# A change to a kernel

A Trainium2 kernel in raw Bass. Each change is traced through the code before it is run; then its result is given, and at the end why.

## The inputs

From the reference program:

~~~python
kernel_name = 'mk_flamingo_gated_d1_seqx_r2_a7fab2'
~~~

The reference program's inputs, by name, type and shape:

~~~text
x: float32 [2, 2048, 512]
ctx_1024: float32 [2, 128, 512]
g_xattn: float32 [1]
g_ffn: float32 [1]
L0_xattn_w_q: float32 [512, 512]
L0_xattn_b_q: float32 [512]
L0_xattn_w_k: float32 [512, 512]
L0_xattn_b_k: float32 [512]
L0_xattn_w_v: float32 [512, 512]
L0_xattn_b_v: float32 [512]
L0_xattn_w_o: float32 [512, 512]
L0_xattn_b_o: float32 [512]
L0_ffn_router_w: float32 [16, 512]
L0_ffn_router_b: float32 [16]
L0_ffn_w1: float32 [16, 512, 2048]
L0_ffn_b1: float32 [16, 2048]
L0_ffn_w2: float32 [16, 2048, 512]
L0_ffn_b2: float32 [16, 512]
~~~

## The kernel

This version passes the check below. Parts that the changes do not touch are left out, as marked.

~~~python
import concourse.bass as bass
from concourse import mybir
from contextlib import ExitStack
F32 = mybir.dt.float32
F32R = mybir.dt.float32r
I32 = mybir.dt.int32
U32 = mybir.dt.uint32
ALU = mybir.AluOpType
ACT = mybir.ActivationFunctionType
AX = mybir.AxisListType
P = 128
D = 512
DC = D // P
H = 16
DH = D // H
HQ = P // DH
KEYS = 128
BATCH = 2
SEQ = 2048
TOK = BATCH * SEQ
GT = 512
TPG = GT // P
G = TOK // GT
GPB = SEQ // GT
NHALF = 2 * TPG
HH = H // 2
SCALE = DH ** -0.5
EPS = 1e-5
E = 16
F = 2048
FU = F // P
CAP = -(-5 * TOK * 2 // (4 * E))
ST = CAP // P
UPL = 2
PAIRS = FU // UPL
NRAW = 4
TABLE = (E + 1) * CAP
assert CAP % P == 0
SLOTS = [
# ... lines 40 to 48 left out
PREP_USES = 6
ITERATIONS = G + 2
LOOP = (2, G - 1)
def uses_of(g):
    def there(u):
        return not isinstance(g, int) or 0 <= g - u[2] < G
    return [u for slot in SLOTS for u in slot if there(u)]
ALL_USES = sum(len(slot) for slot in SLOTS)
LOOP_BASE = PREP_USES + sum(len(uses_of(g)) for g in range(-1, LOOP[0]))
class Work:
    def __init__(self, g):
        self.order = [u[:2] for u in uses_of(g)]
        if isinstance(g, int):
            self.base = PREP_USES + sum(len(uses_of(i)) for i in range(-1, g))
            self.parity = self.base % 2
        else:
            self.base = (g - LOOP[0]) * ALL_USES + LOOP_BASE
            self.parity = LOOP_BASE % 2
        self.g = g
    def has(self, lag):
        return not isinstance(self.g, int) or 0 <= self.g - lag < G
    def bank(self, *use):
        return (self.parity + self.order.index(use)) % 2
    def count(self, *use):
        return self.base + self.order.index(use) + 1
    def count_before(self, *use):
        if isinstance(self.g, int):
            return Work(self.g - 1).count(*use)
        return self.count(*use) - ALL_USES
    def slot(self, j):
        return [u for u in SLOTS[j] if self.has(u[2])]
class Steps:
    def __init__(self, eng, sem):
        self.eng, self.sem, self.base, self.n = eng, sem, 0, 0
    def link(self, ins):
        self.n += 1
        ins.then_inc(self.sem, 1)
        self.eng.wait_ge(self.sem, self.base + self.n)
    def enter(self, base):
        self.base, self.n = base, 0
LINKS_PREP = 2
LINKS_NORM = 14
LINKS_CHOOSE = 4
LINKS_PLACE = 26
def links_of(g):
    def has(lag):
        return not isinstance(g, int) or 0 <= g - lag < G
    return (has(0) * NHALF + has(-1) * LINKS_NORM + has(1) * 2 * LINKS_NORM
            + has(2) * (LINKS_CHOOSE + LINKS_PLACE))
def build(nc, x, ctxT, gx, gf, wqT, bq, wkT, bk, wvT, bv, woT, bo, rwT, rb, w1, b1, w2, b2, out):
    xn_dram = nc.dram_tensor("xn_rows", [TOK + CAP, D], F32, kind="Internal").ap()
    table = nc.dram_tensor("slot_table", [TABLE + 2 * TOK, 2], I32, kind="Internal").ap()
    ctx = ExitStack()
    with ctx:
        def sem(name):
            return ctx.enter_context(nc.semaphore(name))
        psum = ctx.enter_context(nc.psum_tensor("banks", [P, 8, 512], F32))
        def wbank(b):
            return psum[:, 4 + b, :]
        ident = ctx.enter_context(nc.sbuf_tensor("ident", [P, P], F32))
        tgx = ctx.enter_context(nc.sbuf_tensor("tanh_gx", [P, 1], F32))
        tgf = ctx.enter_context(nc.sbuf_tensor("tanh_gf", [P, 1], F32))
        b1_sb = ctx.enter_context(nc.sbuf_tensor("b1_cols", [P, E * FU], F32))
        with ExitStack() as one:
            def sb(name, shape, dt=F32):
                return one.enter_context(nc.sbuf_tensor(name, shape, dt))
# ... lines 115 to 118 left out
            iota_e = sb("iota_e", [P, E])
# ... lines 120 to 122 left out
            tok_f = sb("tok_f", [P, TPG])
            trash_f = sb("trash_f", [P, 2, TPG])
# ... lines 125 to 135 left out
            v_all = sb("v_all", [P, BATCH * D])
            v_cur = sb("v_cur", [P, D])
            x_sb = sb("x_sb", [P, TPG, D])
            xr = sb("xr", [P, TPG, D])
# ... lines 140 to 148 left out
            x2 = sb("x2", [P, 2, D])
            xn2 = sb("xn2", [P, 2, D])
            x2T = sb("x2T", [P, DC, GT])
            stats = sb("stats", [P, TPG, 6])
# ... lines 153 to 157 left out
            nmax = sb("nmax", [P, 2, HH])
# ... lines 159 to 161 left out
            logits = sb("logits", [P, TPG, E])
            top = sb("top", [P, TPG, 8])
            topi = sb("topi", [P, TPG, 8], U32)
            topf = sb("topf", [P, 2, TPG])
            onehot = sb("onehot", [P, 2, TPG, E])
            chosen = sb("chosen", [P, TPG, E])
            run = sb("running_base", [P, TPG + 1, E])
            counts = sb("counts", [P, 2, TPG, E])
            pos = sb("pos", [P, TPG, E])
            prod = sb("prod", [P, 2, TPG, E])
            pk = sb("pk", [P, 2, TPG])
            kept = sb("kept", [P, 2, TPG])
            part = sb("part", [P, 2, TPG])
            dest_f = sb("dest_f", [P, 2, TPG])
            dest = sb("dest", [P, 2, TPG], I32)
            entry = sb("entry", [P, 2, TPG, 2], I32)
            vdiff = sb("vdiff", [P, TPG])
            gexp = sb("gexp", [P, TPG])
            gk = sb("gk", [P, 2, TPG])
            den = sb("den", [P, TPG])
# ... lines 182 to 184 left out
        with ExitStack() as two:
            def sb(name, shape, dt=F32):
                return two.enter_context(nc.sbuf_tensor(name, shape, dt))
# ... lines 188 to 214 left out
        x_loaded = sem("x_loaded")
        xr_loaded = sem("xr_loaded")
        xr_ready = sem("xr_ready")
        dve_step = sem("dve_step")
        xn_ready = sem("xn_ready")
        work_filled = sem("work_filled")
        work_drained = sem("work_drained")
# ... lines 222 to 231 left out
        v_ready = sem("v_ready")
        xn2_ready = sem("xn2_ready")
        x2_stored = [sem(f"x2_stored{i}") for i in range(2)]
        xn2_stored = [sem(f"xn2_stored{i}") for i in range(2)]
        chosen_ready = sem("chosen_ready")
        vdiff_ready = sem("vdiff_ready")
        gexp_done = sem("gexp_done")
        entry_ready = sem("entry_ready")
        scattered = sem("scattered")
        entry_free = sem("entry_free")
# ... lines 242 to 262 left out
        passed = sem("passed")
        b1_taken = sem("b1_taken")
        def wait_apart(eng, s, value):
            eng.wait_ge(s, value)
            eng.sem_inc(passed, 1)
        def first_wait(eng, s, value):
            if not isinstance(value, int) or value > 0:
                eng.wait_ge(s, value)
        def rows_of(t, g):
            return t[bass.ds(g * GT, GT), :].rearrange("(t p) n -> p t n", p=P)
        block = ctx.enter_context(nc.Block())
        @block.sync
        def _(sp):
# ... lines 276 to 290 left out
            for i in range(ST):
                rows = slice(TOK + i * P, TOK + (i + 1) * P)
                sp.dma_start(xn_dram[rows, :], x2[:, 0, :]).then_inc(init_stored, 16)
                sp.dma_start(out[rows, :], x2[:, 0, :]).then_inc(init_stored, 16)
            def loads_and_stores(g):
                w = Work(g)
                if w.has(-1):
                    sp.wait_ge(xn_ready, TPG * g + TPG)
                    sp.dma_start(x_sb[:], rows_of(x, g + 1)).then_inc(x_loaded, 16)
                if w.has(1):
                    for t in range(TPG):
                        rows = bass.ds((g - 1) * GT + t * P, P)
                        sp.wait_ge(work_drained, w.count("O", t))
                        sp.dma_start(out[rows, :], x2[:, t % 2, :]).then_inc(x2_stored[t % 2], 16)
                        if t % 2:
                            for u in (t - 1, t):
                                rows = bass.ds((g - 1) * GT + u * P, P)
                                sp.wait_ge(xn2_ready, (g - 1) * TPG + u + 1)
                                sp.dma_start(xn_dram[rows, :], xn2[:, u % 2, :])\
                                    .then_inc(xn2_stored[u % 2], 16)
                    for i in range(2):
                        sp.wait_ge(x2_stored[i], g * (16 * TPG // 2))
                        sp.wait_ge(xn2_stored[i], g * (16 * TPG // 2))
                    if w.has(0):
                        sp.dma_start(xr[:], rows_of(x, g)).then_inc(xr_loaded, 16)
            for g in range(LOOP[0]):
                loads_and_stores(g)
# ... lines 318 to 362 left out
            def add_bo(g):
                pool.wait_ge(xr_loaded, 16 * g + 16)
                pool.tensor_tensor(xr[:], xr[:], bo_sb[:, None, :].broadcast_to([P, TPG, D]), ALU.add)\
                    .then_inc(xr_ready, 1)
            def scatter(g, t):
                wait_apart(pool, entry_ready, g + 1)
                for k in range(2):
                    pool.indirect_dma_start(
                        out=table[:, :], out_offset=bass.IndirectOffsetOnAxis(ap=dest[:, k, t:t + 1], axis=0),
                        in_=entry[:, k, t, :], in_offset=None).then_inc(scattered, 16)
            def softmax_norm(g, j):
                pool.wait_ge(rinv_ready, NHALF * g + j + 1)
                pool.tensor_tensor(prob[:, j % 2], prob[:, j % 2],
                                   rinv[:, j % 2, :, None].broadcast_to([P, HH, KEYS]), ALU.mult)\
                    .then_inc(prob_ready, 1)
            def step(g):
                w = Work(g)
                for j in range(NHALF):
                    if j >= 1 and w.has(0):
                        softmax_norm(g, j - 1)
                    if j == 0 and w.has(1):
                        softmax_norm(g - 1, NHALF - 1)
                        add_bo(g - 1)
                    if j >= TPG and w.has(2):
                        scatter(g - 2, j - TPG)
                if w.has(2):
                    pool.wait_ge(scattered, (g - 1) * (16 * 2 * TPG))
                    pool.sem_inc(entry_free, 1)
# ... lines 391 to 403 left out
            def load_table(e):
                pool.dma_start(tab_next[:], table[bass.ds(e * CAP, CAP), :].rearrange("(p i) w -> p i w", i=ST))\
                    .then_inc(tab_loaded, 16)
            def gather(e):
                wait_apart(pool, tab_loaded, 16 * e + 16)
                for i in range(ST):
                    pool.indirect_dma_start(
                        out=xg[:, i, :], out_offset=None, in_=xn_dram[:, :],
                        in_offset=bass.IndirectOffsetOnAxis(ap=tab_next[:, i, 0:1], axis=0))\
                        .then_inc(gathered[i], 16)
# ... lines 414 to 444 left out
            def x_hi(w, t):
                act.wait_ge(work_filled, w.count("xT", t))
                act.activation(xnT_h[:, :, t * P:(t + 1) * P],
                               wbank(w.bank("xT", t)).rearrange("p (c n) -> p c n", c=DC), ACT.Copy)\
                    .then_inc(xT_hi, 1)
            def query_hi(w, c):
                act.wait_ge(work_filled, w.count("q", c))
                act.activation(qT_h[:, c, :], wbank(w.bank("q", c)), ACT.Identity,
                               bias=bq_sb[:, c:c + 1]).then_inc(q_hi, 1)
# ... lines 454 to 462 left out
            def take_pT(g, j):
                act.wait_ge(pT_filled, NHALF * g + j + 1)
                h0, t = (j // TPG) * HH, j % TPG
                act.activation(probT[:, h0:h0 + HH, t * P:(t + 1) * P],
                               psum[:, 6:8, :].rearrange("p a (h n) -> p (a h) n", h=HQ), ACT.Copy)\
                    .then_inc(pT_taken, 1)
            def step(g):
                w = Work(g)
                for j in range(NHALF):
                    for kind, i, _ in w.slot(j):
                        if kind == "xT":
                            x_hi(w, i)
                        elif kind == "q":
                            query_hi(w, i)
                        elif kind == "pv":
                            act.wait_ge(work_filled, w.count("pv", i))
                            act.activation(oT_h[:, i, :], wbank(w.bank("pv", i)), ACT.Copy).then_inc(o_hi, 1)
                        elif kind == "rt":
                            act.wait_ge(vdiff_ready, g - 1)
                            act.activation(gexp[:], vdiff[:], ACT.Exp).then_inc(gexp_done, 1)
                    if j < 2 and w.has(1):
                        take_pT(g - 1, NHALF - 2 + j)
                    if j >= 2 and w.has(0):
                        take_pT(g, j - 2)
                    if w.has(0):
                        exps(g, j)
# ... lines 489 to 511 left out
            def rows_hi(e, i):
                act.wait_ge(xg_turned, e * ST + i + 1)
                act.activation(xT_h[:, :, i * P:(i + 1) * P],
                               psum[:, 5 + i % 3, :].rearrange("p (c n) -> p c n", c=DC), ACT.Copy)\
                    .then_inc(xg_hi, 1)
# ... lines 517 to 549 left out
            def take(w, use):
                pe.wait_ge(work_drained, w.count(*use) - 2)
                return wbank(w.bank(*use))
# ... lines 553 to 567 left out
            def turn_x(w, g, t):
                pe.wait_ge(xn_ready, TPG * g + t + 1)
                dst = take(w, ("xT", t))
                for c in range(DC):
                    ins = pe.transpose(dst[:, c * P:(c + 1) * P], xn[:, t % 2, c * P:(c + 1) * P], ident[:])
                ins.then_inc(work_filled, 1)
# ... lines 574 to 619 left out
            def turn_x2(w, g, t):
                pe.wait_ge(xn2_ready, TPG * g + t + 1)
                dst = take(w, ("x2T", t))
                for c in range(DC):
                    ins = pe.transpose(dst[:, c * P:(c + 1) * P], xn2[:, t % 2, c * P:(c + 1) * P], ident[:])
                ins.then_inc(work_filled, 1)
# ... lines 626 to 633 left out
            def count_chosen(w, g):
                pe.wait_ge(chosen_ready, g + 1)
                dst = take(w, ("rt", 0))
                m = chosen[:].rearrange("p t e -> p (t e)")
                pe.matmul(dst[:, 0:TPG * E], before[:], m, start=True, stop=True)
                pe.matmul(dst[:, TPG * E:2 * TPG * E], ones[:], m, start=True, stop=True).then_inc(work_filled, 1)
            def step(g):
                w = Work(g)
                for j in range(NHALF):
                    for kind, i, lag in w.slot(j):
                        if kind == "O":
                            project(w, i)
                        elif kind == "x2T":
                            turn_x2(w, g - lag, i)
                        elif kind == "lg":
                            route_logits(w)
                        elif kind == "xT":
                            turn_x(w, g + 1, i)
                        elif kind == "q":
                            query(w, i)
                        elif kind == "pv":
                            context(w, g - lag, i)
                        elif kind == "rt":
                            count_chosen(w, g - 2)
                    if j < 2 and w.has(1):
                        turn_probs(g - 1, NHALF - 2 + j)
                    if j >= 2 and w.has(0):
                        turn_probs(g, j - 2)
                    if w.has(0):
                        scores(w, g, j)
# ... lines 664 to 728 left out
        def _(dve):
            steps = Steps(dve, dve_step)
            link = steps.link
            def f32(ap):
                return ap.bitcast(F32)
# ... lines 734 to 757 left out
            dve.wait_ge(w_hi, DC + 2)
            dve.tensor_tensor(wq_l[:], raw_w[0], f32(wq_h[:]), ALU.subtract).then_inc(kbd_ready, 1)
            dve.tensor_tensor(wo_l[:], raw_w[3], f32(wo_h[:]), ALU.subtract).then_inc(kbd_ready, 1)
            dve.wait_ge(tanh_done, 2)
            dve.tensor_scalar(bo_sb[:], bo_sb[:], tgx[:, 0:1], None, ALU.mult).then_inc(bo_ready, 1)
            assert steps.n == LINKS_PREP, steps.n
            steps.enter(LINKS_PREP)
            def norm_stats(src, t0, n, to):
                a, b = t0, t0 + n
                mv, rs = to
                for t in range(a, b):
                    ins = dve.bn_stats(stats[:, t, :], src(t))
                link(ins)
                dve.sem_inc(passed, 1)
                for t in range(a, b):
                    ins = dve.bn_aggr(mv[:, t, :], stats[:, t, :])
                link(ins)
                link(dve.tensor_scalar(ve[:, a:b], mv[:, a:b, 1], EPS, None, ALU.add))
                dve.tensor_scalar(nhv[:, a:b], ve[:, a:b], -0.5, None, ALU.mult)
                link(dve.tensor_scalar(nt[:, a:b].bitcast(I32), ve[:, a:b].bitcast(I32), 1, None,
                                       ALU.logical_shift_right))
                link(dve.tensor_scalar(rs[:, a:b].bitcast(I32), nt[:, a:b].bitcast(I32), -1.0, 1597463007.0,
                                       ALU.mult, ALU.add))
                for r in range(3):
                    link(dve.tensor_tensor(nt[:, a:b], rs[:, a:b], rs[:, a:b], ALU.mult))
                    link(dve.tensor_tensor(nt[:, a:b], nt[:, a:b], nhv[:, a:b], ALU.mult))
                    ins = dve.scalar_tensor_tensor(out=rs[:, a:b], in0=nt[:, a:b], scalar=1.5, in1=rs[:, a:b],
                                                   op0=ALU.add, op1=ALU.mult)
                    if r < 2:
                        link(ins)
                link(ins)
            def normalise(dst, src, t, to):
                mv, rs = to
                return dve.tensor_scalar(dst, src, mv[:, t, 0:1], rs[:, t:t + 1], ALU.subtract, ALU.mult)
            def x_stats(g):
                dve.wait_ge(x_loaded, 16 * g + 16)
                norm_stats(lambda t: x_sb[:, t, :], 0, TPG, x_mv)
            def x_norm(t):
                normalise(xn[:, t % 2, :], x_sb[:, t, :], t, x_mv).then_inc(xn_ready, 1)
            def x_lo(w, g, t):
                dve.wait_ge(xT_hi, TPG * g + t + 1)
                ts = slice(t * P, (t + 1) * P)
                dve.tensor_tensor(xnT_l[:, :, ts], wbank(w.bank("xT", t)).rearrange("p (c n) -> p c n", c=DC),
                                  f32(xnT_h[:, :, ts]), ALU.subtract).then_inc(work_drained, 1)
            def query_lo(w, g, c):
                dve.wait_ge(q_hi, DC * g + c + 1)
                dve.scalar_tensor_tensor(out=qT_l[:, c, :], in0=wbank(w.bank("q", c)),
                                         scalar=bq_sb[:, c:c + 1], in1=f32(qT_h[:, c, :]),
                                         op0=ALU.add, op1=ALU.subtract).then_inc(work_drained, 1)
            def context_lo(w, g, c):
                dve.wait_ge(o_hi, DC * g + c + 1)
                dve.tensor_tensor(oT_l[:, c, :], wbank(w.bank("pv", c)), f32(oT_h[:, c, :]),
                                  ALU.subtract).then_inc(work_drained, 1)
            def row_max(g, j):
                b = j % 2
                dve.wait_ge(s_filled, NHALF * g + j + 1)
                link(dve.tensor_reduce(nmax[:, b, :].rearrange("p (a h) -> p a h", a=2),
                                       psum[:, 2 * b:2 * b + 2, :].rearrange("p a (h k) -> p a h k", h=HQ),
                                       AX.X, ALU.max, negate=True))
                dve.tensor_scalar(nbias[:, b, :], nmax[:, b, :], SCALE, None, ALU.mult).then_inc(nbias_ready, 1)
            def reciprocals(g, j):
                b = j % 2
                dve.wait_ge(exp_done, NHALF * g + j + 1)
                dve.reciprocal(rinv[:, b, :], psums[:, b, :]).then_inc(rinv_ready, 1)
            def residual(w, g, t):
                if t == 0:
                    dve.wait_ge(xr_ready, g + 1)
                if t % 2 == 0:
                    first_wait(dve, xn2_ready, g * TPG + t)
                dve.wait_ge(work_filled, w.count("O", t))
                if t >= 2:
                    dve.wait_ge(x2_stored[t % 2], g * (16 * TPG // 2) + 16 * (t // 2))
                dve.scalar_tensor_tensor(out=x2[:, t % 2, :], in0=wbank(w.bank("O", t)), scalar=tgx[:, 0:1],
                                         in1=xr[:, t, :], op0=ALU.mult, op1=ALU.add).then_inc(work_drained, 1)
            def norm_pair(w, g, t):
                dve.wait_ge(work_drained, w.count("O", t))
                norm_stats(lambda u: x2[:, u % 2, :], t - 1, 2, pair_mv)
                for u in (t - 1, t):
                    if u >= 2:
                        dve.wait_ge(xn2_stored[u % 2], g * (16 * TPG // 2) + 16 * (u // 2))
                    normalise(xn2[:, u % 2, :], x2[:, u % 2, :], u, pair_mv).then_inc(xn2_ready, 1)
            def take_x2T(w, t):
                dve.wait_ge(work_filled, w.count("x2T", t))
                dve.tensor_copy(x2T[:, :, t * P:(t + 1) * P],
                                wbank(w.bank("x2T", t)).rearrange("p (c n) -> p c n", c=DC))\
                    .then_inc(work_drained, 1)
            def take_logits(w):
                dve.wait_ge(work_filled, w.count("lg", 0))
                dve.tensor_tensor(logits[:], wbank(w.bank("lg", 0))[:, 0:TPG * E].rearrange(
                    "p (t e) -> p t e", t=TPG), rb_sb[:, None, :].broadcast_to([P, TPG, E]), ALU.add)\
                    .then_inc(work_drained, 1)
            def take_counts(w):
                dve.wait_ge(work_filled, w.count("rt", 0))
                dve.tensor_copy(counts[:].rearrange("p a t e -> p (a t e)"),
                                wbank(w.bank("rt", 0))[:, 0:2 * TPG * E]).then_inc(work_drained, 1)
            def choose(w, g):
                wait_apart(dve, work_drained, w.count("lg", 0))
                for t in range(TPG):
                    ins = dve.max(top[:, t, :], logits[:, t, :])
                link(ins)
                dve.sem_inc(passed, 1)
                for t in range(TPG):
                    ins = dve.max_index(topi[:, t, :], top[:, t, :], logits[:, t, :])
                link(ins)
                dve.tensor_tensor(vdiff[:], top[:, :, 1], top[:, :, 0], ALU.subtract).then_inc(vdiff_ready, 1)
                link(dve.tensor_copy(topf[:], topi[:, :, 0:2].rearrange("p t k -> p k t")))
                for k in range(2):
                    ins = dve.tensor_tensor(onehot[:, k], iota_e[:, None, :].broadcast_to([P, TPG, E]),
                                            topf[:, k, :, None].broadcast_to([P, TPG, E]), ALU.is_equal)
                link(ins)
                dve.tensor_tensor(chosen[:], onehot[:, 0], onehot[:, 1], ALU.add).then_inc(chosen_ready, 1)
            def place(w, g):
                dve.wait_ge(work_drained, w.count("rt", 0))
                for t in range(TPG):
                    link(dve.tensor_tensor(run[:, t + 1, :], run[:, t, :], counts[:, 1, t, :], ALU.add))
                link(dve.tensor_tensor(pos[:], counts[:, 0], run[:, 0:TPG, :], ALU.add))
                dve.tensor_copy(run[:, 0, :], run[:, TPG, :])
                for k in range(2):
                    ins = dve.tensor_tensor(prod[:, k], onehot[:, k], pos[:], ALU.mult)
                link(ins)
                link(dve.tensor_reduce(pk[:], prod[:], AX.X, ALU.add))
                dve.tensor_scalar(kept[:], pk[:], float(CAP), None, ALU.is_lt)
                link(dve.tensor_scalar(part[:], pk[:], float(P), None, ALU.is_ge))
                for m in range(2, ST):
                    link(dve.scalar_tensor_tensor(out=part[:], in0=pk[:], scalar=float(m * P), in1=part[:],
                                                  op0=ALU.is_ge, op1=ALU.add))
                link(dve.tensor_scalar(part[:], part[:], -float(P * ST - 1), None, ALU.mult))
                link(dve.scalar_tensor_tensor(out=dest_f[:], in0=pk[:], scalar=float(ST), in1=part[:],
                                              op0=ALU.mult, op1=ALU.add))
                link(dve.scalar_tensor_tensor(out=dest_f[:], in0=topf[:], scalar=float(CAP), in1=dest_f[:],
                                              op0=ALU.mult, op1=ALU.add))
                link(dve.tensor_tensor(dest_f[:], dest_f[:], trash_f[:], ALU.subtract))
                link(dve.tensor_tensor(dest_f[:], dest_f[:], kept[:], ALU.mult))
                link(dve.tensor_tensor(dest_f[:], dest_f[:], trash_f[:], ALU.add))
                dve.wait_ge(gexp_done, g + 1)
                link(dve.tensor_scalar(den[:], gexp[:], 1.0, None, ALU.add))
                link(dve.reciprocal(gk[:, 0, :], den[:]))
                link(dve.tensor_tensor(gk[:, 1, :], gk[:, 0, :], gexp[:], ALU.mult))
                link(dve.tensor_tensor(gk[:], gk[:], kept[:], ALU.mult))
                link(dve.tensor_tensor(den[:], gk[:, 0, :], gk[:, 1, :], ALU.add))
                link(dve.tensor_scalar(den[:], den[:], 1e-9, None, ALU.add))
                link(dve.reciprocal(den[:], den[:]))
                for k in range(2):
                    ins = dve.tensor_tensor(gk[:, k, :], gk[:, k, :], den[:], ALU.mult)
                link(ins)
                dve.wait_ge(entry_free, g + 1)
                dve.tensor_copy(dest[:], dest_f[:])
                for k in range(2):
                    dve.tensor_copy(entry[:, k, :, 0], tok_f[:])
                link(dve.tensor_scalar(entry[:, :, :, 1].bitcast(F32), gk[:], tgf[:, 0:1], None, ALU.mult))
                dve.tensor_scalar(tok_f[:], tok_f[:], float(GT), None, ALU.add)
                dve.tensor_scalar(trash_f[:], trash_f[:], float(GT), None, ALU.add).then_inc(entry_ready, 1)
                dve.wait_ge(entry_ready, g + 1)
            def step(g, links):
                steps.enter(links)
                w = Work(g)
                for j in range(NHALF):
                    for kind, i, lag in w.slot(j):
                        if kind == "O":
                            residual(w, g - 1, i)
                        elif kind == "x2T":
                            take_x2T(w, i)
                        elif kind == "lg":
                            take_logits(w)
                        elif kind == "xT":
                            x_lo(w, g + 1, i)
                        elif kind == "q":
                            query_lo(w, g - lag, i)
                        elif kind == "pv":
                            context_lo(w, g - lag, i)
                        elif kind == "rt":
                            take_counts(w)
                    if j >= 1 and w.has(0):
                        reciprocals(g, j - 1)
                    if j == 0 and w.has(1):
                        reciprocals(g - 1, NHALF - 1)
                    if w.has(0):
                        row_max(g, j)
                    if j == 0 and w.has(-1):
                        x_stats(g + 1)
                    if 2 <= j < 2 + TPG and w.has(-1):
                        x_norm(j - 2)
                    if j == 1 and w.has(2):
                        choose(w, g - 2)
                    if j == 3 and w.has(0):
                        dve.tensor_scalar(v_cur[:], v_all[:, bass.ds((g // GPB) * D, D)], 1.0, None, ALU.mult)\
                            .then_inc(v_ready, 1)
                    if j == 3 and w.has(2):
                        place(w, g - 2)
                    if j in (4, 6) and w.has(1):
                        norm_pair(w, g - 1, j - 3)
                assert steps.n == links_of(g), (steps.n, links_of(g))
            w = Work(-1)
            x_stats(0)
# ... lines 952 to 979 left out
            def rows_lo(e, i):
                dve.wait_ge(xg_hi, e * ST + i + 1)
                cols = slice(i * P, (i + 1) * P)
                dve.tensor_tensor(xT_l[:, :, cols], psum[:, 5 + i % 3, :].rearrange("p (c n) -> p c n", c=DC),
                                  f32(xT_h[:, :, cols]), ALU.subtract).then_inc(xg_split, 1)
# ... lines 985 to 1004 left out
def _cols(v):
    import numpy as np
    return np.ascontiguousarray(v.reshape(-1, P).T)
def kernel(x, ctx_1024, g_xattn, g_ffn, L0_xattn_w_q, L0_xattn_b_q, L0_xattn_w_k, L0_xattn_b_k, L0_xattn_w_v,
# ... lines 1009 to 1013 left out
    def t(a):
        return np.ascontiguousarray(np.asarray(a).T)
    w1 = np.asarray(L0_ffn_w1).reshape(E, DC, P, PAIRS, UPL, P).transpose(0, 3, 2, 4, 1, 5)
    w2 = np.asarray(L0_ffn_w2).reshape(E, PAIRS, UPL, P, D).transpose(0, 1, 3, 2, 4)
    ins = [
        ("x", np.asarray(x).reshape(TOK, D)),
        ("ctxT", t(np.asarray(ctx_1024).reshape(BATCH * KEYS, D))),
        ("gx", np.asarray(g_xattn).reshape(1, 1)),
        ("gf", np.asarray(g_ffn).reshape(1, 1)),
        ("wqT", t(L0_xattn_w_q)), ("bq", _cols(np.asarray(L0_xattn_b_q))),
# ... lines 1024 to 1034 left out
    for name, a in ins:
        a = np.ascontiguousarray(a)
        arrays["in_" + name] = a
        args.append(nc.dram_tensor("in_" + name, a.shape, mybir.dt.from_np(a.dtype), kind="ExternalInput").ap())
    args.append(nc.dram_tensor("out_rows", [TOK + CAP, D], F32, kind="ExternalOutput").ap())
# ... lines 1040 to 1043 left out
~~~

## The check

Each version is built for the chip and then run in the instruction-level simulator with its race detector on. The run must end, and the outputs must be finite and agree with the reference within bounds. A version can fail by a data race, a semaphore race, a deadlock, NaN or inf, wrong values, a read of memory that it has not written, or a refusal by the build. The simulator fills memory that was never written with NaN and refuses most reads of bytes that still belong to an earlier tile.

## Change 1, to the kernel above

~~~diff
--- before.py
+++ after.py
@@ -46,6 +46,16 @@
     [("x2T", 0, 1), ("O", 3, 1), ("x2T", 1, 1), ("xT", 3, -1)],
     [("q", 0, -1), ("q", 1, -1)],
 ]
+SIDE = [
+    [["x stats 0"], ["x stats 1"], [], ["x stats 2"], [], ["x stats 3"]],
+    [["x mean"], ["x seed"], ["c 0"], ["c 1"], ["c 2"]],
+    [["x root 0"], ["x root 1"], ["x root 2"], ["x norm 0"]],
+    [["p stats 0", "v"], [], ["t 0"], ["t 1"], ["x norm 1", "t 2"]],
+    [["p stats 1", "p mean"], ["p seed"], ["p root 0"], ["x norm 2", "p root 1", "t 3"]],
+    [["r stats 2"], ["p root 2"], ["t 4"], ["p norm 0", "p norm 1", "x norm 3"]],
+    [[], ["r stats 3"], ["r mean"], ["r seed"], ["r root 0"], ["r root 1"]],
+    [["r root 2"], ["r norm 2"], ["r norm 3"], []],
+]
 PREP_USES = 6
 ITERATIONS = G + 2
 LOOP = (2, G - 1)
@@ -80,20 +90,24 @@
 class Steps:
     def __init__(self, eng, sem):
         self.eng, self.sem, self.base, self.n = eng, sem, 0, 0
-    def link(self, ins):
+    def signal(self, ins):
         self.n += 1
         ins.then_inc(self.sem, 1)
+    def wait(self):
         self.eng.wait_ge(self.sem, self.base + self.n)
+    def link(self, ins):
+        self.signal(ins)
+        self.wait()
     def enter(self, base):
         self.base, self.n = base, 0
 LINKS_PREP = 2
-LINKS_NORM = 14
+LINKS_NORM = 13
 LINKS_CHOOSE = 4
-LINKS_PLACE = 26
+LINKS_PLACE = 23
 def links_of(g):
     def has(lag):
         return not isinstance(g, int) or 0 <= g - lag < G
-    return (has(0) * NHALF + has(-1) * LINKS_NORM + has(1) * 2 * LINKS_NORM
+    return (has(0) * NHALF + has(-1) * (TPG + LINKS_NORM) + has(1) * (TPG + 2 * LINKS_NORM)
             + has(2) * (LINKS_CHOOSE + LINKS_PLACE))
 def build(nc, x, ctxT, gx, gf, wqT, bq, wkT, bk, wvT, bv, woT, bo, rwT, rb, w1, b1, w2, b2, out):
     xn_dram = nc.dram_tensor("xn_rows", [TOK + CAP, D], F32, kind="Internal").ap()
@@ -146,7 +160,7 @@
             probT = sb("probT", [P, H, GT])
             oT_h = sb("oT_h", [P, DC, GT], F32R)
             oT_l = sb("oT_l", [P, DC, GT], F32R)
-            x2 = sb("x2", [P, 2, D])
+            x2 = sb("x2", [P, 3, D])
             xn2 = sb("xn2", [P, 2, D])
             x2T = sb("x2T", [P, DC, GT])
             stats = sb("stats", [P, TPG, 6])
@@ -171,7 +185,7 @@
             prod = sb("prod", [P, 2, TPG, E])
             pk = sb("pk", [P, 2, TPG])
             kept = sb("kept", [P, 2, TPG])
-            part = sb("part", [P, 2, TPG])
+            offs = sb("offs", [P, 2, TPG])
             dest_f = sb("dest_f", [P, 2, TPG])
             dest = sb("dest", [P, 2, TPG], I32)
             entry = sb("entry", [P, 2, TPG, 2], I32)
@@ -301,7 +315,7 @@
                     for t in range(TPG):
                         rows = bass.ds((g - 1) * GT + t * P, P)
                         sp.wait_ge(work_drained, w.count("O", t))
-                        sp.dma_start(out[rows, :], x2[:, t % 2, :]).then_inc(x2_stored[t % 2], 16)
+                        sp.dma_start(out[rows, :], x2[:, t % 3, :]).then_inc(x2_stored[t % 3 > 0], 16)
                         if t % 2:
                             for u in (t - 1, t):
                                 rows = bass.ds((g - 1) * GT + u * P, P)
@@ -762,36 +776,38 @@
             dve.tensor_scalar(bo_sb[:], bo_sb[:], tgx[:, 0:1], None, ALU.mult).then_inc(bo_ready, 1)
             assert steps.n == LINKS_PREP, steps.n
             steps.enter(LINKS_PREP)
-            def norm_stats(src, t0, n, to):
-                a, b = t0, t0 + n
-                mv, rs = to
-                for t in range(a, b):
-                    ins = dve.bn_stats(stats[:, t, :], src(t))
-                link(ins)
+            def row_stats(src, t):
+                steps.signal(dve.bn_stats(stats[:, t, :], src))
+            def row_means(to, a, b):
+                steps.wait()
                 dve.sem_inc(passed, 1)
                 for t in range(a, b):
-                    ins = dve.bn_aggr(mv[:, t, :], stats[:, t, :])
-                link(ins)
+                    ins = dve.bn_aggr(to[0][:, t, :], stats[:, t, :])
+                steps.signal(ins)
+            def root_seed(to, a, b):
+                mv, rs = to
+                steps.wait()
                 link(dve.tensor_scalar(ve[:, a:b], mv[:, a:b, 1], EPS, None, ALU.add))
                 dve.tensor_scalar(nhv[:, a:b], ve[:, a:b], -0.5, None, ALU.mult)
                 link(dve.tensor_scalar(nt[:, a:b].bitcast(I32), ve[:, a:b].bitcast(I32), 1, None,
                                        ALU.logical_shift_right))
-                link(dve.tensor_scalar(rs[:, a:b].bitcast(I32), nt[:, a:b].bitcast(I32), -1.0, 1597463007.0,
-                                       ALU.mult, ALU.add))
-                for r in range(3):
-                    link(dve.tensor_tensor(nt[:, a:b], rs[:, a:b], rs[:, a:b], ALU.mult))
-                    link(dve.tensor_tensor(nt[:, a:b], nt[:, a:b], nhv[:, a:b], ALU.mult))
-                    ins = dve.scalar_tensor_tensor(out=rs[:, a:b], in0=nt[:, a:b], scalar=1.5, in1=rs[:, a:b],
-                                                   op0=ALU.add, op1=ALU.mult)
-                    if r < 2:
-                        link(ins)
-                link(ins)
+                steps.signal(dve.tensor_scalar(rs[:, a:b].bitcast(I32), nt[:, a:b].bitcast(I32), -1.0,
+                                               1597463007.0, ALU.mult, ALU.add))
+            def root_round(to, a, b):
+                rs = to[1]
+                steps.wait()
+                link(dve.tensor_tensor(nt[:, a:b], rs[:, a:b], rs[:, a:b], ALU.mult))
+                link(dve.tensor_tensor(nt[:, a:b], nt[:, a:b], nhv[:, a:b], ALU.mult))
+                steps.signal(dve.scalar_tensor_tensor(out=rs[:, a:b], in0=nt[:, a:b], scalar=1.5,
+                                                      in1=rs[:, a:b], op0=ALU.add, op1=ALU.mult))
             def normalise(dst, src, t, to):
                 mv, rs = to
+                steps.wait()
                 return dve.tensor_scalar(dst, src, mv[:, t, 0:1], rs[:, t:t + 1], ALU.subtract, ALU.mult)
-            def x_stats(g):
-                dve.wait_ge(x_loaded, 16 * g + 16)
-                norm_stats(lambda t: x_sb[:, t, :], 0, TPG, x_mv)
+            def x_stats(g, t):
+                if t == 0:
+                    dve.wait_ge(x_loaded, 16 * g + 16)
+                row_stats(x_sb[:, t, :], t)
             def x_norm(t):
                 normalise(xn[:, t % 2, :], x_sb[:, t, :], t, x_mv).then_inc(xn_ready, 1)
             def x_lo(w, g, t):
@@ -811,9 +827,14 @@
             def row_max(g, j):
                 b = j % 2
                 dve.wait_ge(s_filled, NHALF * g + j + 1)
-                link(dve.tensor_reduce(nmax[:, b, :].rearrange("p (a h) -> p a h", a=2),
-                                       psum[:, 2 * b:2 * b + 2, :].rearrange("p a (h k) -> p a h k", h=HQ),
-                                       AX.X, ALU.max, negate=True))
+                steps.signal(dve.tensor_reduce(
+                    nmax[:, b, :].rearrange("p (a h) -> p a h", a=2),
+                    psum[:, 2 * b:2 * b + 2, :].rearrange("p a (h k) -> p a h k", h=HQ),
+                    AX.X, ALU.max, negate=True))
+                return steps.base + steps.n
+            def scale_max(j, found):
+                b = j % 2
+                dve.wait_ge(dve_step, found)
                 dve.tensor_scalar(nbias[:, b, :], nmax[:, b, :], SCALE, None, ALU.mult).then_inc(nbias_ready, 1)
             def reciprocals(g, j):
                 b = j % 2
@@ -822,20 +843,21 @@
             def residual(w, g, t):
                 if t == 0:
                     dve.wait_ge(xr_ready, g + 1)
-                if t % 2 == 0:
-                    first_wait(dve, xn2_ready, g * TPG + t)
+                if t == 0:
+                    first_wait(dve, xn2_ready, g * TPG)
+                if t == 3:
+                    dve.wait_ge(xn2_ready, g * TPG + 1)
+                    dve.wait_ge(x2_stored[0], g * (16 * 2) + 16)
                 dve.wait_ge(work_filled, w.count("O", t))
+                dve.scalar_tensor_tensor(out=x2[:, t % 3, :], in0=wbank(w.bank("O", t)), scalar=tgx[:, 0:1],
+                                         in1=xr[:, t, :], op0=ALU.mult, op1=ALU.add).then_inc(work_drained, 1)
+            def x2_stats(w, t):
+                dve.wait_ge(work_drained, w.count("O", t))
+                row_stats(x2[:, t % 3, :], t)
+            def x2_norm(g, t):
                 if t >= 2:
-                    dve.wait_ge(x2_stored[t % 2], g * (16 * TPG // 2) + 16 * (t // 2))
-                dve.scalar_tensor_tensor(out=x2[:, t % 2, :], in0=wbank(w.bank("O", t)), scalar=tgx[:, 0:1],
-                                         in1=xr[:, t, :], op0=ALU.mult, op1=ALU.add).then_inc(work_drained, 1)
-            def norm_pair(w, g, t):
-                dve.wait_ge(work_drained, w.count("O", t))
-                norm_stats(lambda u: x2[:, u % 2, :], t - 1, 2, pair_mv)
-                for u in (t - 1, t):
-                    if u >= 2:
-                        dve.wait_ge(xn2_stored[u % 2], g * (16 * TPG // 2) + 16 * (u // 2))
-                    normalise(xn2[:, u % 2, :], x2[:, u % 2, :], u, pair_mv).then_inc(xn2_ready, 1)
+                    dve.wait_ge(xn2_stored[t % 2], g * (16 * TPG // 2) + 16 * (t // 2))
+                normalise(xn2[:, t % 2, :], x2[:, t % 3, :], t, pair_mv).then_inc(xn2_ready, 1)
             def take_x2T(w, t):
                 dve.wait_ge(work_filled, w.count("x2T", t))
                 dve.tensor_copy(x2T[:, :, t * P:(t + 1) * P],
@@ -850,105 +872,147 @@
                 dve.wait_ge(work_filled, w.count("rt", 0))
                 dve.tensor_copy(counts[:].rearrange("p a t e -> p (a t e)"),
                                 wbank(w.bank("rt", 0))[:, 0:2 * TPG * E]).then_inc(work_drained, 1)
-            def choose(w, g):
-                wait_apart(dve, work_drained, w.count("lg", 0))
-                for t in range(TPG):
-                    ins = dve.max(top[:, t, :], logits[:, t, :])
-                link(ins)
-                dve.sem_inc(passed, 1)
-                for t in range(TPG):
-                    ins = dve.max_index(topi[:, t, :], top[:, t, :], logits[:, t, :])
-                link(ins)
-                dve.tensor_tensor(vdiff[:], top[:, :, 1], top[:, :, 0], ALU.subtract).then_inc(vdiff_ready, 1)
-                link(dve.tensor_copy(topf[:], topi[:, :, 0:2].rearrange("p t k -> p k t")))
-                for k in range(2):
-                    ins = dve.tensor_tensor(onehot[:, k], iota_e[:, None, :].broadcast_to([P, TPG, E]),
-                                            topf[:, k, :, None].broadcast_to([P, TPG, E]), ALU.is_equal)
-                link(ins)
-                dve.tensor_tensor(chosen[:], onehot[:, 0], onehot[:, 1], ALU.add).then_inc(chosen_ready, 1)
-            def place(w, g):
-                dve.wait_ge(work_drained, w.count("rt", 0))
-                for t in range(TPG):
-                    link(dve.tensor_tensor(run[:, t + 1, :], run[:, t, :], counts[:, 1, t, :], ALU.add))
-                link(dve.tensor_tensor(pos[:], counts[:, 0], run[:, 0:TPG, :], ALU.add))
-                dve.tensor_copy(run[:, 0, :], run[:, TPG, :])
-                for k in range(2):
-                    ins = dve.tensor_tensor(prod[:, k], onehot[:, k], pos[:], ALU.mult)
-                link(ins)
-                link(dve.tensor_reduce(pk[:], prod[:], AX.X, ALU.add))
-                dve.tensor_scalar(kept[:], pk[:], float(CAP), None, ALU.is_lt)
-                link(dve.tensor_scalar(part[:], pk[:], float(P), None, ALU.is_ge))
-                for m in range(2, ST):
-                    link(dve.scalar_tensor_tensor(out=part[:], in0=pk[:], scalar=float(m * P), in1=part[:],
-                                                  op0=ALU.is_ge, op1=ALU.add))
-                link(dve.tensor_scalar(part[:], part[:], -float(P * ST - 1), None, ALU.mult))
-                link(dve.scalar_tensor_tensor(out=dest_f[:], in0=pk[:], scalar=float(ST), in1=part[:],
-                                              op0=ALU.mult, op1=ALU.add))
-                link(dve.scalar_tensor_tensor(out=dest_f[:], in0=topf[:], scalar=float(CAP), in1=dest_f[:],
-                                              op0=ALU.mult, op1=ALU.add))
-                link(dve.tensor_tensor(dest_f[:], dest_f[:], trash_f[:], ALU.subtract))
-                link(dve.tensor_tensor(dest_f[:], dest_f[:], kept[:], ALU.mult))
-                link(dve.tensor_tensor(dest_f[:], dest_f[:], trash_f[:], ALU.add))
-                dve.wait_ge(gexp_done, g + 1)
-                link(dve.tensor_scalar(den[:], gexp[:], 1.0, None, ALU.add))
-                link(dve.reciprocal(gk[:, 0, :], den[:]))
-                link(dve.tensor_tensor(gk[:, 1, :], gk[:, 0, :], gexp[:], ALU.mult))
-                link(dve.tensor_tensor(gk[:], gk[:], kept[:], ALU.mult))
-                link(dve.tensor_tensor(den[:], gk[:, 0, :], gk[:, 1, :], ALU.add))
-                link(dve.tensor_scalar(den[:], den[:], 1e-9, None, ALU.add))
-                link(dve.reciprocal(den[:], den[:]))
-                for k in range(2):
-                    ins = dve.tensor_tensor(gk[:, k, :], gk[:, k, :], den[:], ALU.mult)
-                link(ins)
-                dve.wait_ge(entry_free, g + 1)
-                dve.tensor_copy(dest[:], dest_f[:])
-                for k in range(2):
-                    dve.tensor_copy(entry[:, k, :, 0], tok_f[:])
-                link(dve.tensor_scalar(entry[:, :, :, 1].bitcast(F32), gk[:], tgf[:, 0:1], None, ALU.mult))
-                dve.tensor_scalar(tok_f[:], tok_f[:], float(GT), None, ALU.add)
-                dve.tensor_scalar(trash_f[:], trash_f[:], float(GT), None, ALU.add).then_inc(entry_ready, 1)
-                dve.wait_ge(entry_ready, g + 1)
+            def choose(w, part):
+                if part == 0:
+                    wait_apart(dve, work_drained, w.count("lg", 0))
+                    for t in range(TPG):
+                        ins = dve.max(top[:, t, :], logits[:, t, :])
+                    steps.signal(ins)
+                elif part == 1:
+                    steps.wait()
+                    dve.sem_inc(passed, 1)
+                    for t in range(TPG):
+                        ins = dve.max_index(topi[:, t, :], top[:, t, :], logits[:, t, :])
+                    steps.signal(ins)
+                else:
+                    steps.wait()
+                    dve.tensor_tensor(vdiff[:], top[:, :, 1], top[:, :, 0], ALU.subtract).then_inc(vdiff_ready, 1)
+                    link(dve.tensor_copy(topf[:], topi[:, :, 0:2].rearrange("p t k -> p k t")))
+                    for k in range(2):
+                        ins = dve.tensor_tensor(onehot[:, k], iota_e[:, None, :].broadcast_to([P, TPG, E]),
+                                                topf[:, k, :, None].broadcast_to([P, TPG, E]), ALU.is_equal)
+                    link(ins)
+                    dve.tensor_tensor(chosen[:], onehot[:, 0], onehot[:, 1], ALU.add).then_inc(chosen_ready, 1)
+            def place(w, g, part):
+                if part == 0:
+                    dve.wait_ge(work_drained, w.count("rt", 0))
+                    for t in range(TPG):
+                        link(dve.tensor_tensor(run[:, t + 1, :], run[:, t, :], counts[:, 1, t, :], ALU.add))
+                    steps.signal(dve.tensor_tensor(pos[:], counts[:, 0], run[:, 0:TPG, :], ALU.add))
+                elif part == 1:
+                    steps.wait()
+                    dve.tensor_copy(run[:, 0, :], run[:, TPG, :])
+                    for k in range(2):
+                        ins = dve.tensor_tensor(prod[:, k], onehot[:, k], pos[:], ALU.mult)
+                    link(ins)
+                    link(dve.tensor_reduce(pk[:], prod[:], AX.X, ALU.add))
+                    dve.tensor_scalar(kept[:], pk[:], float(CAP), None, ALU.is_lt)
+                    steps.signal(dve.tensor_scalar(offs[:], pk[:], float(P), None, ALU.is_ge))
+                elif part == 2:
+                    steps.wait()
+                    for m in range(2, ST):
+                        link(dve.scalar_tensor_tensor(out=offs[:], in0=pk[:], scalar=float(m * P), in1=offs[:],
+                                                      op0=ALU.is_ge, op1=ALU.add))
+                    link(dve.tensor_scalar(offs[:], offs[:], -float(P * ST - 1), None, ALU.mult))
+                    link(dve.scalar_tensor_tensor(out=dest_f[:], in0=pk[:], scalar=float(ST), in1=offs[:],
+                                                  op0=ALU.mult, op1=ALU.add))
+                    steps.signal(dve.scalar_tensor_tensor(out=dest_f[:], in0=topf[:], scalar=float(CAP),
+                                                          in1=dest_f[:], op0=ALU.mult, op1=ALU.add))
+                elif part == 3:
+                    steps.wait()
+                    dve.wait_ge(gexp_done, g + 1)
+                    link(dve.tensor_scalar(den[:], gexp[:], 1.0, None, ALU.add))
+                    dve.tensor_tensor(dest_f[:], dest_f[:], trash_f[:], ALU.subtract)
+                    link(dve.reciprocal(gk[:, 0, :], den[:]))
+                    dve.tensor_tensor(dest_f[:], dest_f[:], kept[:], ALU.mult)
+                    link(dve.tensor_tensor(gk[:, 1, :], gk[:, 0, :], gexp[:], ALU.mult))
+                    dve.tensor_tensor(dest_f[:], dest_f[:], trash_f[:], ALU.add)
+                    link(dve.tensor_tensor(gk[:], gk[:], kept[:], ALU.mult))
+                    steps.signal(dve.tensor_tensor(den[:], gk[:, 0, :], gk[:, 1, :], ALU.add))
+                else:
+                    steps.wait()
+                    link(dve.tensor_scalar(den[:], den[:], 1e-9, None, ALU.add))
+                    link(dve.reciprocal(den[:], den[:]))
+                    for k in range(2):
+                        ins = dve.tensor_tensor(gk[:, k, :], gk[:, k, :], den[:], ALU.mult)
+                    link(ins)
+                    dve.wait_ge(entry_free, g + 1)
+                    dve.tensor_copy(dest[:], dest_f[:])
+                    for k in range(2):
+                        dve.tensor_copy(entry[:, k, :, 0], tok_f[:])
+                    link(dve.tensor_scalar(entry[:, :, :, 1].bitcast(F32), gk[:], tgf[:, 0:1], None, ALU.mult))
+                    dve.tensor_scalar(tok_f[:], tok_f[:], float(GT), None, ALU.add)
+                    dve.tensor_scalar(trash_f[:], trash_f[:], float(GT), None, ALU.add).then_inc(entry_ready, 1)
+            def piece(w, g, name):
+                what, *rest = name.split()
+                i = int(rest[-1]) if rest and rest[-1].isdigit() else None
+                if what == "v":
+                    if w.has(0):
+                        dve.tensor_scalar(v_cur[:], v_all[:, bass.ds((g // GPB) * D, D)], 1.0, None, ALU.mult)\
+                            .then_inc(v_ready, 1)
+                elif what == "c":
+                    if w.has(2):
+                        choose(w, i)
+                elif what == "t":
+                    if w.has(2):
+                        place(w, g - 2, i)
+                elif w.has({"x": -1, "p": 1, "r": 1}[what]):
+                    to, a, b = {"x": (x_mv, 0, TPG), "p": (pair_mv, 0, 2), "r": (pair_mv, 2, 4)}[what]
+                    if rest[0] == "stats":
+                        x_stats(g + 1, i) if what == "x" else x2_stats(w, i)
+                    elif rest[0] == "mean":
+                        row_means(to, a, b)
+                    elif rest[0] == "seed":
+                        root_seed(to, a, b)
+                    elif rest[0] == "root":
+                        root_round(to, a, b)
+                    else:
+                        x_norm(i) if what == "x" else x2_norm(g - 1, i)
+            def drain(w, g, kind, i, lag):
+                if kind == "O":
+                    residual(w, g - 1, i)
+                elif kind == "x2T":
+                    take_x2T(w, i)
+                elif kind == "lg":
+                    take_logits(w)
+                elif kind == "xT":
+                    x_lo(w, g + 1, i)
+                elif kind == "q":
+                    query_lo(w, g - lag, i)
+                elif kind == "pv":
+                    context_lo(w, g - lag, i)
+                elif kind == "rt":
+                    take_counts(w)
             def step(g, links):
                 steps.enter(links)
                 w = Work(g)
                 for j in range(NHALF):
-                    for kind, i, lag in w.slot(j):
-                        if kind == "O":
-                            residual(w, g - 1, i)
-                        elif kind == "x2T":
-                            take_x2T(w, i)
-                        elif kind == "lg":
-                            take_logits(w)
-                        elif kind == "xT":
-                            x_lo(w, g + 1, i)
-                        elif kind == "q":
-                            query_lo(w, g - lag, i)
-                        elif kind == "pv":
-                            context_lo(w, g - lag, i)
-                        elif kind == "rt":
-                            take_counts(w)
+                    *after_use, before_scaling, at_end = SIDE[j]
+                    for use, pieces in zip(SLOTS[j], after_use):
+                        if w.has(use[2]):
+                            drain(w, g, *use)
+                        for name in pieces:
+                            piece(w, g, name)
                     if j >= 1 and w.has(0):
                         reciprocals(g, j - 1)
                     if j == 0 and w.has(1):
                         reciprocals(g - 1, NHALF - 1)
                     if w.has(0):
-                        row_max(g, j)
-                    if j == 0 and w.has(-1):
-                        x_stats(g + 1)
-                    if 2 <= j < 2 + TPG and w.has(-1):
-                        x_norm(j - 2)
-                    if j == 1 and w.has(2):
-                        choose(w, g - 2)
-                    if j == 3 and w.has(0):
-                        dve.tensor_scalar(v_cur[:], v_all[:, bass.ds((g // GPB) * D, D)], 1.0, None, ALU.mult)\
-                            .then_inc(v_ready, 1)
-                    if j == 3 and w.has(2):
-                        place(w, g - 2)
-                    if j in (4, 6) and w.has(1):
-                        norm_pair(w, g - 1, j - 3)
+                        found = row_max(g, j)
+                    for name in before_scaling:
+                        piece(w, g, name)
+                    if w.has(0):
+                        scale_max(j, found)
+                    for name in at_end:
+                        piece(w, g, name)
                 assert steps.n == links_of(g), (steps.n, links_of(g))
             w = Work(-1)
-            x_stats(0)
+            for t in range(TPG):
+                x_stats(0, t)
+            row_means(x_mv, 0, TPG)
+            root_seed(x_mv, 0, TPG)
+            for _ in range(3):
+                root_round(x_mv, 0, TPG)
             for t in range(TPG):
                 if t >= 2:
                     x_lo(w, 0, t - 2)
~~~

### Trace

1. The diff, hunk by hunk.
   - `SIDE`: eight rows of named DVE pieces.
   - `Steps`: `link` is split into `signal` and `wait`. `LINKS_NORM` becomes 13, `LINKS_PLACE` 23, and `links_of` adds TPG twice.
   - `x2` goes from 2 to 3 slots of 2 KiB. `part` is renamed `offs`.
   - SP: the x2 store uses slot `t % 3` and semaphore `x2_stored[t % 3 > 0]`.
   - DVE norm: `norm_stats` splits into `row_stats`, `row_means`, `root_seed` and `root_round`; `normalise` gains a wait.
   - `row_max` splits off `scale_max`, which waits on a remembered `dve_step` value.
   - `residual`, `x2_stats` and `x2_norm` replace the pair code.
   - `choose` has three parts and `place` five; the closing `entry_ready` wait is gone.
   - `step` runs `drain` and `piece` by `SIDE`. The prep norm is spelled out.

2. `SIDE` against `SLOTS`. `zip(SLOTS[j], after_use)` would drop uses silently if a row were short. Row lengths less two are 4, 3, 2, 3, 2, 2, 4, 2, which total 22. The uses are O 4, x2T 4, xT 4, q 4, pv 4, lg 1, rt 1, also 22. Rows 6 and 7 are printed in the diff context with 4 and 2 uses, which agree. Rows 0 to 5 of `SLOTS` are left out.

3. Link counts. Norm: mean 1, ve, nt and rs 3, rounds 9, which is 13; the row statistics add 4 for x and 4 for the two pairs. Choose: 1 + 1 + 2 = 4. For place, CAP = 640 and ST = 5. The parts give 5, 3, 3 + 1 + 2 = 6, 5 and 4, total 23. `row_max` gives NHALF. Prep for g = -1 gives 4 + 13 = 17 = `links_of(-1)`. The assertion holds.

4. Slots of x2. t = 0, 1, 2, 3 map to slots 0, 1, 2, 0 and semaphores 0, 1, 1, 0, so each semaphore gains 32 per group. SP's end wait `g * 32` is the full total of both. `residual` at t = 3 overwrites slot 0 and waits `x2_stored[0] >= g*32 + 16`. Only the t = 0 store can supply that, because the t = 3 store is issued after this residual. Semaphore 1 has two DMAs in flight, and the Trainium skill's DMA page warns that a partial count on a shared semaphore proves nothing; only the full 32 is waited on, so it is sound.

5. Can slots 1 and 2 be overwritten while the previous group's stores run? At t = 0 DVE waits `xr_ready, g + 1`. Pool's `add_bo` follows the xr load, which SP issues only after both `x2_stored` and `xn2_stored` reach the total for all earlier groups. `xn2_ready >= g*TPG` covers the norm's reads. For t = 3, `xn2_ready >= 4g + 1` covers the slot-0 norm, issued at the end of row 5, before row 6's O 3. No cycle forms: SP stores x2 row 0 as soon as O 0 drains.

6. xn2. "r norm 2" rewrites xn2 slot 0 in row 7. The store wait remains, and PE's reading of x2T 0 and 1 is finished because `take_x2T` waited for both in row 6. "p norm 0" of the next group comes after `xr_ready`.

7. Shared scratch `stats`, `ve`, `nhv`, `nt`. The x roots end in row 2, before p mean and p seed in row 4. The p roots end in row 5, before r seed in row 6; r stats 2 in row 5 touches stats column 2 only, already consumed by x mean. r root 2 in row 7 precedes the next x stats. `nhv` is unsignalled but lies before nt's link on the same in-order VectorE queue.

8. Deferred waits. Does a later `steps.wait()` cover an earlier signal? It waits on the current n, and VectorE is strict FIFO, so it covers all earlier signals. `scale_max` waits `found`, captured right after `row_max`; intervening pieces only raise the count. `normalise` waits for root 2. Parts c 1, c 2 and t 1 to t 4 each begin with `steps.wait()`.

9. Place part 3. `dest_f -= trash_f` is unsignalled, then the reciprocal is linked before `dest_f *= kept`; the gk1 link then separates that from `+= trash_f`, and the final den signal is waited on by part 4 before `dest` is copied. The den and gk chain is linked at each dependence. Interleaving is ordered.

10. The removed `entry_ready` wait. tok_f and trash_f are next read in the next iteration's parts 3 and 4, after many later `dve_step` waits. In the last iteration nothing of DVE follows t 4, but Pool's `scatter` waits `entry_ready`, and the gathers and `rows_lo` lie behind that scatter and the table load. How phase-two loads by other engines are held is in lines left out.

11. Deadlock by the later t 4. Pool at j = 4 does softmax 3, then waits `entry_ready`, before softmax 4. DVE reaches t 4 in row 5 after `row_max(5)`. PE's scores 5 follow `turn_probs(g, 3)`, which needs softmax 3, not softmax 4. ACT's exp 4 needs nbias 4, already given. `entry_free` comes from Pool's previous iteration. `gexp_done` is wanted at the end of row 4, and ACT had vdiff from row 1. No ring is visible; `exps` and `scores` are left out in part.

12. "v" moved ahead within row 3. Would v_cur be rewritten while PE still reads it for the earlier group? "p stats 0" in the same cell needs O 0 already drained, or DVE would stall for ever. O 0 contracts every chunk of oT, so all four pv of that group were drained by `context_lo`, which waits `o_hi` after PE finished. The place of O 0 is in a left-out row, and the old pair order is compatible with it in row 3. The same holds for O 1 in row 4 and O 2 in row 5.

13. x norms keep their old row ends, so xn reuse is unchanged. x stats 0 waits x_loaded earlier; SP issues that load at the iteration's start, after the previous group's r norm 3, and needs nothing from this iteration.

14. Operands: the same instructions and dtypes. `dve.max` and `max_index` and `bn_aggr` keep their separating `sem_inc`. SBUF grows 2 KiB per partition; the total cannot be formed from the printed lines.

15. Weighing. No fault was found. The riskiest new access is O 3's write to x2 slot 0, closed by `dve.wait_ge(x2_stored[0], g * (16 * 2) + 16)` with the xn2_ready wait before it. The residual risks are the unseen `SLOTS` rows and the phase-two handover. The forecast is a pass.

Verdict before the run: it passes the check (chance of passing: 79 in 100).

### Result

The version passed the check.

## Why change 1 passed

A near version deadlocked:

~~~text
DeadlockException: Deadlock detected!
simulate(): machine quiescent with 8 timeline(s) still parked — deadlock:
  Core 0: DVE waits for an instruction of its own.
  The program has branches, so an instruction said to be still to come may never run.
  Core 0: DVE is stuck at I-4412 (EventSemaphore, just before kernel.py:851): xn2_ready (Sem127) is 0 and must be >= 2. DVE I-4431 (TensorScalarPtr, kernel.py:806) would add 1, but comes 10 instructions after this wait, on the same engine; 15 more instructions would add to it.
[cut]
~~~

From that version to this one:

~~~diff
--- before.py
+++ after.py
@@ -161,5 +161,5 @@
             oT_h = sb("oT_h", [P, DC, GT], F32R)
             oT_l = sb("oT_l", [P, DC, GT], F32R)
-            x2 = sb("x2", [P, 2, D])
+            x2 = sb("x2", [P, 3, D])
             xn2 = sb("xn2", [P, 2, D])
             x2T = sb("x2T", [P, DC, GT])
@@ -316,5 +316,5 @@
                         rows = bass.ds((g - 1) * GT + t * P, P)
                         sp.wait_ge(work_drained, w.count("O", t))
-                        sp.dma_start(out[rows, :], x2[:, t % 2, :]).then_inc(x2_stored[t % 2], 16)
+                        sp.dma_start(out[rows, :], x2[:, t % 3, :]).then_inc(x2_stored[t % 3 > 0], 16)
                         if t % 2:
                             for u in (t - 1, t):
@@ -844,18 +844,19 @@
                 if t == 0:
                     dve.wait_ge(xr_ready, g + 1)
-                if t % 2 == 0:
-                    first_wait(dve, xn2_ready, g * TPG + t)
+                if t == 0:
+                    first_wait(dve, xn2_ready, g * TPG)
+                if t == 3:
+                    dve.wait_ge(xn2_ready, g * TPG + 1)
+                    dve.wait_ge(x2_stored[0], g * (16 * 2) + 16)
                 dve.wait_ge(work_filled, w.count("O", t))
-                if t >= 2:
-                    dve.wait_ge(x2_stored[t % 2], g * (16 * TPG // 2) + 16 * (t // 2))
-                dve.scalar_tensor_tensor(out=x2[:, t % 2, :], in0=wbank(w.bank("O", t)), scalar=tgx[:, 0:1],
+                dve.scalar_tensor_tensor(out=x2[:, t % 3, :], in0=wbank(w.bank("O", t)), scalar=tgx[:, 0:1],
                                          in1=xr[:, t, :], op0=ALU.mult, op1=ALU.add).then_inc(work_drained, 1)
             def x2_stats(w, t):
                 dve.wait_ge(work_drained, w.count("O", t))
-                row_stats(x2[:, t % 2, :], t)
+                row_stats(x2[:, t % 3, :], t)
             def x2_norm(g, t):
                 if t >= 2:
                     dve.wait_ge(xn2_stored[t % 2], g * (16 * TPG // 2) + 16 * (t // 2))
-                normalise(xn2[:, t % 2, :], x2[:, t % 2, :], t, pair_mv).then_inc(xn2_ready, 1)
+                normalise(xn2[:, t % 2, :], x2[:, t % 3, :], t, pair_mv).then_inc(xn2_ready, 1)
             def take_x2T(w, t):
                 dve.wait_ge(work_filled, w.count("x2T", t))
~~~

The easiest place to break is DVE waiting on its own later instruction. "r stats 2" stands in the first cell of row 5 and waits for `w.count("O", t)`, so O 2 is drained by then. "p norm 0" and "p norm 1", which raise `xn2_ready`, stand at the end of row 5.

The near version kept two slots and `first_wait(dve, xn2_ready, g * TPG + t)` for even t. With g = 0 and t = 2 the wait needs 2. The message reports exactly that: `xn2_ready (Sem127) is 0 and must be >= 2`, with I-4431 adding 1 but coming 10 instructions after the wait on DVE. That I-4431 is "p norm 0" is likely.

The passing version has `x2 = sb("x2", [P, 3, D])`. O 2 goes to slot 2 and needs no norm of its own group. Only O 3 reuses slot 0, in row 6, after both norms, under `dve.wait_ge(xn2_ready, g * TPG + 1)` and `dve.wait_ge(x2_stored[0], g * (16 * 2) + 16)`. SP's store of row 0 waits for `work_drained` and, through SP's own order, for an `xn_ready` count and stores that earlier iterations supply, so it closes no ring.

The deciding rule comes from code and message: DVE's instructions run in order, so a wait cannot be met by a later one of the same engine.

The trace in hindsight. The forecast was right. Step 5 decided it: it set the slot-0 norm at the end of row 5 against O 3 in row 6 and found no cycle; step 4 had shown that only the t = 0 store can bring `x2_stored[0]` to `g*32 + 16`.



Step 6 leaves a gap: it takes `xr_ready` for the xn2 stores and does not speak of PE's reads for x2T 2 and 3. Part "c 0" in row 1 waits for the logits, which likely need all four x2T; `route_logits` is left out.

Steps 2, 10, 11 and 12 lean on left-out lines: `SLOTS` rows 0 to 5, the phase-two loads, `exps`, `scores` and `project`. Step 11's word on `entry_free` does not hold in iteration 2: no earlier Pool step has raised it, so that first count must come from a left-out line. The result settles these doubts for the simulator; a chip was not run.

To carry over. When a norm is cut into pieces placed later in one engine's order, recheck every wait of that engine on the norm's semaphore: the increments it needs must stand before it, or the buffer must gain a slot so that the wait can move.
